# A change to a kernel

A Trainium2 kernel in raw Bass. Each change is traced through the code before it is run; then its result is given, and at the end why.

## The inputs

From the reference program:

~~~python
kernel_name = 'mk_seq_preln_d1_jaxref_r4_d8db09'
~~~

The reference program's inputs, by name, type and shape:

~~~text
L0_attn_x: float32 [8, 1024, 512]
L0_attn_W_to_kv: float32 [128, 512]
L0_attn_W_compress: float32 [64, 128]
L0_attn_ln_gamma: float32 [64]
L0_attn_ln_beta: float32 [64]
L0_attn_W_q_comp: float32 [64, 64]
L0_attn_W_kv_comp: float32 [128, 64]
L0_attn_W_comp2lat: float32 [128, 64]
L0_attn_W_out_res: float32 [512, 128]
L0_attn_b_out_res: float32 [512]
L0_ffn_W1: float32 [2048, 512]
L0_ffn_W2: float32 [512, 2048]
L0_ffn_W3: float32 [2048, 512]
~~~

## The kernel

This version passes the check below. Parts that the changes do not touch are left out, as marked.

~~~python
from collections import namedtuple
from contextlib import ExitStack
import numpy as np
import concourse.bass as bass
from concourse import mybir
F32 = mybir.dt.float32
F32R = mybir.dt.float32r
F16 = mybir.dt.float16
BF16 = mybir.dt.bfloat16
I32 = mybir.dt.int32
ALU = mybir.AluOpType
ACT = mybir.ActivationFunctionType
AX = mybir.AxisListType
NC = 16
NS = 8
NH = 16
NK = NS * NH
EPS = 1e-5
WTK, WCT, WQ, WK, WV, WCL, WOR, GB, BIAS, NSM = 0, 512, 576, 640, 704, 832, 896, 1408, 1410, 1922
HAD, IDN, IDD, MSK, ONE, NCST = 0, 128, 256, 320, 576, 577
SJ = (8, 9, 10, 11, 12, 13, 14, 15, 0, 1, 2, 3, 4, 5, 6, 7)
Tile = namedtuple("Tile", "S T O P E high low PT oh ol")
WFORM = (0, 4, 5, 1, 2, 6, 3)
XPLACE = ((0, 0), (0, 0), (0, 0), (0, 1), (1, 0), (1, 1), (0, 1))
ODD = 42
TILE0 = 19
NSLOT = 57
def slots(s, f):
    z = f - (4 if s == 0 else 3)
    return [(c, z - ODD * c) for c in range(2) if 0 <= z - ODD * c < NSLOT]
SCALE_AT = dict(zip((1, 5, 12, 20, 26, 32, 38, 44, 58, 62, 68, 76, 83, 92), range(2, NH)))
SPLIT_AT = {9 + i: i for i in range(16)}
SPLIT_END = {9 + 4 * i + 4: i for i in range(4)}
SUMS_AT = 6
def one(a):
    return a + 1
def tile_no(a, t):
    return 4 * a + t + 1
def group_no(a, t, g):
    return 12 * (a // 2) + 4 * (a % 2) + t * (1 + a % 2) + g + 1
def groups(a):
    return 1 + a % 2
def pt_no(a, t):
    return 32 * (tile_no(a, t) - 8)
def tile_slot(a, t):
    return TILE0 + (6 + 2 * (a % 2)) * t
def end_slot(a):
    return tile_slot(a, 3) + 7
def gu_no(k, i):
    return 7 * k + i + 1
def xf_no(s, i):
    return 7 * s + ((0, 2, 4, 1, 3, 5, 6)[i] if s == 0 else i) + 1
def xload_no(s, i):
    return 32 * ((3, 2, 2)[i % 3] * (s - 1) + i // 3 + 1)
def d_no(q, t):
    return 8 * q + t + 1
class Waits:
    def __init__(self, engine):
        self.engine, self.known = engine, {}
    def wait_ge(self, sem, value):
        if self.known.get(sem, 0) < value:
            self.engine.wait_ge(sem, value)
            self.known[sem] = value
class Steps:
    def __init__(self, waits, sem):
        self.waits, self.sem, self.n = waits, sem, 0
    def mark(self, instruction):
        instruction.then_inc(self.sem, 1)
        self.n += 1
        return self.n
    def after(self, n):
        self.waits.wait_ge(self.sem, n)
def build_kernel(nc, x, xT, w13, w13t, w2, small, cst, tab, wscr, w2scr, w2tmp, out):
    with ExitStack() as ctx:
        def sb(name, shape, dt):
            return ctx.enter_context(nc.sbuf_tensor(name, shape, dt))
        class S:
            pass
        def sem(name):
            return ctx.enter_context(nc.semaphore(name))
        H = sb("H", [128, 2, 4, 2, 1024], F16)
        W2S = sb("W2S", [128, 2, 4, 2, 512], F16)
        WS = sb("WS", [128, 2, 2, 7, 256], F16)
        XF = sb("XF", [128, 2, 7, 1024], F16)
        XS = sb("XS", [128, 2, 4, 512], F32)
        ring = sb("ring", [128, 16, 512], F32)
        WX = sb("WX", [128, 2048], F32)
        RAW = sb("RAW", [128, 4, 256], F32)
        sc = sb("sc", [128, 256], F32)
        SH = sb("SH", [128, 2, 512], F32)
        p5 = sb("p5", [128, 512], F32)
        tabs = sb("tabs", [128, 1024], F32)
        Q = sb("Q", [128, 512], F32R)
        Kh = sb("Kh", [128, 1024], F32R)
        Kl = sb("Kl", [128, 1024], F32R)
        V = sb("V", [128, 8, 128], F16)
        xraw = sb("xraw", [128, 2, 512], F32)
        xs = sb("xs", [128, 512], F32)
        PB = sb("PB", [128, 1024], F32)
        Ph = sb("Ph", [128, 1024], F16)
        Pl = sb("Pl", [128, 1024], F16)
        PT = sb("PT", [128, 2, 1024], F16)
# ... lines 103 to 118 left out
        XY = ctx.enter_context(nc.psum_tensor("XY", [128, 1024], F32))
        PF = ctx.enter_context(nc.psum_tensor("PF", [128, 4, 512], F32))
        PD = ctx.enter_context(nc.psum_tensor("PD", [128, 2, 512], F32))
        X, Y = XY[:, 0:512], XY[:, 512:1024]
        X16, Y16 = X.bitcast(F16), Y.bitcast(F16)
        WF = WX[:, 0:1792].rearrange("p (f c) -> p f c", f=7)
        dg = WX[:, 1792:2048]
        VT = Q
        G, U = PD[:, 0, :], PD[:, 1, :]
# ... lines 128 to 141 left out
        W2R = [b[:, o:o + 4096].bitcast(F32) for b in (other, w2s) for o in (0, 4096)]
        span = [slice(0, 128), slice(128, 384), slice(384, 768)]
        E0 = [PB[:, s] for s in span] + [hd]
        H0 = [Ph[:, s] for s in span] + [s16[:, 0:512]]
        L0 = [Pl[:, s] for s in span] + [s16[:, 512:1024]]
        PF01, PF23 = (PF[:, i:i + 2, :].rearrange("p a b -> p (a b)") for i in (0, 2))
        def own(a, t):
            o = ((oh, ol), (oh2, ol2))[t % 2]
            if a == 0:
                b = PF[:, t, :]
                return Tile(b, b, b[:, 0:128], b, E0[t], H0[t], L0[t], (PT[:, t % 2, :],), o[0], o[1])
            b = (XY[:, :], PF01, PF23, XY[:, :])[t]
            e, h, l, pt = ((PB2, Ph2, Pl2, PT2), (PB[:, :], Ph[:, :], Pl[:, :], PT))[t % 2]
            u, v = (512, 0) if t == 2 else (0, 512)
            return Tile(b, b[:, v:v + 512], b[:, u:u + 128], b[:, v:v + 512], e, h, l, (pt[:, 0, :], pt[:, 1, :]), o[0], o[1])
        def before(t):
            return (0, group_no(0, 3, 0), group_no(1, 0, 1), group_no(1, 1, 1))[t]
        def col1(a, t, i):
            c = (64, 192)[a] + 4 * t + i
            return st[:, c:c + 1]
        def work(a):
            b = PB2 if a == 1 else PB
            return b[:, 0:256], b[:, 256:512], b[:, 512:1024]
        def lat(a, i):
            return banks(a)[1].rearrange("p (t c) -> p t c", t=4)[:, :, 64 * i:64 * i + 64]
        def banks(a):
            return (PF[:, 0, :], PF[:, 1, :]) if a == 0 else (X, Y)
        had, idn, ones = cs[:, HAD:HAD + 128], cs[:, IDN:IDN + 128], cs[:, ONE:ONE + 1]
        idd, msk = cs[:, IDD:IDD + 64], cs[:, MSK:MSK + 128]
        gam, bet = wsm[:, GB:GB + 1], wsm[:, GB + 1:GB + 2]
        def colt(T, i):
            c = 64 + 8 * (T % 2) + i
            return st[:, c:c + 1]
        def xsrc(a, k):
            if a == 1:
                return XS[:, 1, k, :]
            return SH[:, k - 2, :] if a == 0 and k >= 2 else xraw[:, k % 2, :]
        def xparts(a, k):
            if a == 1 and k % 2:
                return Mh[:, :], Ml[:, :]
            b = slice(0, 512) if a % 2 == 0 and k % 2 == 0 else slice(512, 1024)
            return Kh[:, b], Kl[:, b]
        def home(a, t):
            return t + (4 + a // 2 % 2 * 8 if a % 2 else (0, 8, 16)[a // 2 % 3])
        def tenant(a):
            return a // 2 // (2 if a % 2 else 3)
        def xrow(a, t):
            r = home(a, t)
            return ring[:, r, :] if r < 16 else WX[:, t * 512:(t + 1) * 512]
        def xquarter(s, half, k):
            if s == 0:
                return XS[:, half, 2 * k:2 * k + 2, :].rearrange("p f (t c) -> p f t c", t=4)
            return XS[:, half, :, k * 256:(k + 1) * 256]
        def xblock(s, i):
            return xquarter(s, *XPLACE[i])
        def xpart(s, i, m):
            if s == 0:
                return XF[:, m, i, :].rearrange("p (t f c) -> p f t c", t=4, f=2)
            return staging(i, m).rearrange("p (t c) -> p t c", t=4)
        def staging(i, m):
            return ((Ph[:, :], Pl[:, :]), (PT[:, 0, :], PT[:, 1, :]),
                    tuple(PB[:, h * 512:(h + 1) * 512].bitcast(F16) for h in range(2)))[i % 3][m]
        def parts_taken(a, t):
            return (d_PT, pt_no(a, t) - 32) if pt_no(a, t) > 32 else (p_tr, group_no(1, 3, 1))
        def cuts(w):
            return [(s, min(w, s + 512)) for s in range(0, w, 512)]
        d_small, d_cst, d_tab, d_had = sem("d_small"), sem("d_cst"), sem("d_tab"), sem("d_had")
        d_tmp, d_w2v = sem("d_tmp"), [sem(f"d_w2v{i}") for i in range(2)]
        d_w2 = [sem(f"d_w2{q}") for q in range(4)]
        d_x = [sem(f"d_x{r}") for r in range(20)]
        d_xT = [sem(f"d_xT{k}") for k in range(8)]
        d_n = [sem(f"d_n{h}") for h in range(7)]
        d_raw, d_PT = sem("d_raw"), sem("d_PT")
        d_XF = [sem(f"d_XF{i}") for i in range(3)]
# ... lines 216 to 221 left out
        p_gu, p_d = sem("p_gu"), sem("p_d")
        a_xh, a_wc, a_id, a_cT, a_c0, a_wph = sem("a_xh"), sem("a_wc"), sem("a_id"), sem("a_cT"), sem("a_c0"), sem("a_wph")
        a_nm, a_VT, a_kh, a_k2, a_qh, a_m = sem("a_nm"), sem("a_VT"), sem("a_kh"), sem("a_k2"), sem("a_qh"), sem("a_m")
        a_ex, a_ph, a_PT, a_ol, a_xn = sem("a_ex"), sem("a_ph"), sem("a_PT"), sem("a_ol"), sem("a_xn")
        a_fe, a_sq, a_w2, a_sc, a_wh, a_xf = (sem(f"a_{s}") for s in ("fe", "sq", "w2", "sc", "wh", "xf"))
        a_cb, a_p5, a_sb, a_sc2, a_hi = (sem(f"a_{s}") for s in ("cb", "p5", "silB", "silC", "hi"))
        v_step = sem("v_step")
        v_cc, v_xl, v_wc, v_wf, v_pb, v_wg, v_wp = (sem(f"v_{s}") for s in ("cc", "xl", "wc", "wf", "pb", "wg", "wpl"))
        v_c0 = sem("v_c0")
        v_V, v_rk, v_yk, v_rq, v_xq, v_K, v_Q = (sem(f"v_{s}") for s in ("V", "rk", "yk", "rq", "xq", "K", "Q"))
        v_bn, v_ka, v_kg, v_bb, v_M = (sem(f"v_{s}") for s in ("bn", "ka", "kg", "bb", "M"))
        v_mx, v_pl, v_ri, v_oh, v_o, v_x2, v_xs = (sem(f"v_{s}") for s in ("mx", "pl", "ri", "oh", "o", "x2", "xs"))
        v_sc1, v_g2, v_s2, v_w2, v_wl = (sem(f"v_{s}") for s in ("sc1", "g2", "s2", "w2", "wl"))
        v_t, v_xf = sem("v_t"), sem("v_xf")
        v_c, v_e, v_hE, v_hA, v_lo, v_ev = (sem(f"v_{s}") for s in ("c", "e", "hE", "hA", "lo", "ev"))
        g_bias = sem("g_bias")
        g_dg, g_wm, g_s, g_wl = (sem(f"g_{s}") for s in ("dg", "wm", "s", "wl"))
        block = ctx.enter_context(nc.Block())
        @block.sync
        def _(sp):
            w = Waits(sp)
            def load_x(a):
                if tenant(a):
                    w.wait_ge(d_out[home(a, 0) // 4], 64 * tenant(a))
                elif a == 4:
                    w.wait_ge(a_wh, 2 * NH)
                    w.wait_ge(g_wl, NH)
                    w.wait_ge(v_wl, NH)
                    w.wait_ge(p_wb, NH)
                elif a >= 2:
                    w.wait_ge(v_bb, 1)
                    w.wait_ge(v_M, 1)
                    w.wait_ge(a_m, 4)
                for t in range(4):
                    sp.dma_start(xrow(a, t), x[(a * 4 + t) * 128:(a * 4 + t + 1) * 128, :]).then_inc(d_x[home(a, t)], 16)
            def load_xT(a, k):
                if a > 1:
                    w.wait_ge(v_xl, tile_no(a, k - 2) if k >= 2 else tile_no(a - 1, k + 2))
                sp.dma_start(xsrc(a, k), xT[a, :, k, :]).then_inc(d_xT[4 * a + k if a < 2 else k % 2], 16)
            def norm_rows(h):
                if h >= 7:
                    w.wait_ge(a_nm, 2 * (h - 7) + 2)
                sp.dma_start(rows[:, h % 7, :], w13[:, h, :]).then_inc(d_n[h % 7], 16)
            def load_w2(q):
                sp.dma_start(W2R[q], w2[:, q * 2048:(q + 1) * 2048]).then_inc(d_w2[q], 16)
            def store_half(q):
                w.wait_ge(a_fe, 4 * q + 4)
                sp.dma_start(w2tmp.rearrange("(p b) d -> p (b d)", b=16)[:, q * 2048:(q + 1) * 2048], W2R[q]).then_inc(d_tmp, 16)
            def load_had16():
                w.wait_ge(p_fm, NH)
                sp.dma_start(had, cst[:, NCST:NCST + 128]).then_inc(d_had, 16)
            def load_half(i):
                v = SJ[4 * i]
                w.wait_ge(d_tmp, 64)
                if i >= 2:
                    w.wait_ge(p_fm, NH + 4 * i - 4)
                rows128 = w2tmp.rearrange("(v p) d -> p v d", p=128)
                sp.dma_start(W2R[i % 2].rearrange("p (v d) -> p v d", v=4), rows128[:, v:v + 4, :]).then_inc(d_w2v[i % 2], 16)
            def load_raw(h):
                if h:
                    w.wait_ge(g_wm, 2 * h)
                sp.dma_start(RAW[:, :, :].rearrange("p f c -> p (f c)"), w13t[:, h, :]).then_inc(d_raw, 16)
            def store_forms(h):
                w.wait_ge(a_wh, 2 * h + 2)
                w.wait_ge(g_wl, h + 1)
                w.wait_ge(v_wl, h + 1)
                sp.dma_start(wscr[h], WS[:, h % 2].rearrange("p a b c -> p (a b c)")).then_inc(d_wst[h % 2], 16)
            def load_forms(k):
                h = k % NH
                if k < NH + 2:
                    w.wait_ge(d_wst[h % 2], 16 * 8)
                w.wait_ge(p_gu, gu_no(k - 2, 6))
                sp.dma_start(WS[:, h % 2].rearrange("p a b c -> p (a b c)"), wscr[h]).then_inc(d_wld[h % 2], 16)
            def store_w2(i):
                q = (2, 3, 0, 1)[i]
                w.wait_ge(v_w2, 4 * i + 4)
                sp.dma_start(w2scr[q], W2S[:, q % 2].rearrange("p a b c -> p (a b c)")).then_inc(d_w2st[q % 2], 16)
            def load_w2s(q):
                w.wait_ge(d_w2st[q % 2], 32)
                w.wait_ge(p_d, d_no(q - 2, 7))
                sp.dma_start(W2S[:, q % 2].rearrange("p a b c -> p (a b c)"), w2scr[q % 4]).then_inc(d_w2ld[q % 2], 16)
            def store(s, t):
                a = 2 * s + t // 4
                w.wait_ge(v_ev, d_no(4 * s + 3, t))
                sp.dma_start(out[(s * 8 + t) * 128:(s * 8 + t + 1) * 128, :], xrow(a, t % 4)).then_inc(d_out[home(a, 0) // 4], 16)
            def transposes(a, t):
                ns = 4 * (a % 2) + t + 1
                w.wait_ge(v_pl, group_no(a, t, groups(a) - 1))
                w.wait_ge(p_pv, group_no(a, t, 0) - 1)
                for h in range(2):
                    sp.dma_start_transpose(PT[:, h, 0:ns * 128].rearrange("p (s c) -> p s c", c=128),
                                           (Ph, Pl)[h][:, 0:ns * 128]).then_inc(d_PT, 16)
            def load_form(s, i):
                w.wait_ge(p_gu, gu_no(NH * s - 1, i))
                w.wait_ge(a_xf, xf_no(s, i))
                for m in range(2):
                    if m:
                        w.wait_ge(v_xf, xf_no(s, i))
                    sp.dma_start_transpose(XF[:, m, i, :].rearrange("p (b c) -> p b c", c=128), staging(i, m)).then_inc(d_XF[i % 3], 16)
            def attention(a, slot):
                for t in range(4):
                    if slot == tile_slot(a, t) + 3:
                        transposes(a, t)
                if slot in (0, 1):
                    load_xT(a, slot + 2)
                if slot == 3 and a > 1:
                    load_x(a)
                if slot == ODD - 5 and a + 1 < NC:
                    load_xT(a + 1, 0)
                    load_xT(a + 1, 1)
            sp.dma_start(wsm[:, 0:NSM], small).then_inc(d_small, 16)
            for k in range(4):
                load_xT(0, k)
            sp.dma_start(cs[:, :], cst[:, 0:NCST]).then_inc(d_cst, 16)
            load_x(0)
            for k in range(4):
                load_xT(1, k)
            sp.dma_start(tabs[:, :], tab).then_inc(d_tab, 16)
            load_x(1)
            for q in range(4):
                load_w2(q)
            for h in range(7):
                norm_rows(h)
            load_raw(0)
            store_half(0)
            norm_rows(7)
            norm_rows(8)
            norm_rows(9)
            norm_rows(10)
            store_half(1)
            norm_rows(11)
            norm_rows(12)
            load_raw(1)
            norm_rows(13)
            norm_rows(14)
            norm_rows(15)
            store_half(2)
            store_half(3)
            load_had16()
            load_half(0)
            load_half(1)
            store_forms(0)
            load_raw(2)
            store_forms(1)
            load_xT(2, 0)
            load_xT(2, 1)
            for k in range(NK):
                s, h = divmod(k, NH)
                for j in range(7):
                    if s + 1 < NS:
                        for c, slot in slots(s, 7 * h + j):
                            attention(2 * s + 2 + c, slot)
                    f = 7 * h + j
                    if s + 1 < NS:
                        if f == 105:
                            load_form(s + 1, 0)
                        if f == 106:
                            load_form(s + 1, 1)
                        if f == 108:
                            load_form(s + 1, 2)
                        if f == 110:
                            load_form(s + 1, 3)
                        if f == 111:
                            load_form(s + 1, 4)
                    if s:
                        if f == 0:
                            load_form(s, 5)
                        if f == 2:
                            load_form(s, 6)
                    if s and j == 0 and 1 <= h <= 4:
                        store(s - 1, 2 * h - 2)
                    if s and j == 3 and 1 <= h <= 4:
                        store(s - 1, 2 * h - 1)
                    if j == 2 and k % 4 == 0 and k >= 8:
                        load_w2s(k // 4)
                    if s == 0 and j == 3 and 1 <= h < NH - 1:
                        store_forms(h + 1)
                    if s == 0 and j == 6 and h < NH - 3:
                        load_raw(h + 3)
                    if s == 0 and 7 * h + j in SPLIT_END:
                        i = SPLIT_END[7 * h + j]
                        if i < 2:
                            load_half(i + 2)
                        store_w2(i)
                if NH <= k + 2 < NK:
                    load_forms(k + 2)
            for t in range(8):
                store(NS - 1, t)
            for s in range(NS - 3, NS):
                for a in (2 * s, 2 * s + 1):
                    w.wait_ge(d_out[home(a, 0) // 4], 64 * (tenant(a) + 1))
        @block.tensor
        def _(pe):
            w = Waits(pe)
            xfree = yfree = None
            def cproj(a, k):
                nonlocal xfree
                b, _ = banks(a)
                w.wait_ge(v_xl, tile_no(a, k))
                w.wait_ge(v_wc, 1)
                if k == 0 and a == 1:
                    w.wait_ge(v_pb, 1)
                elif k == 0 and a:
                    w.wait_ge(*xfree)
                h, l = xparts(a, k)
                pe.matmul(b, Wc[:, k, :], h, start=k == 0, stop=False)
                pe.matmul(b, Wc[:, k, :], l, start=False, stop=k == 3).then_inc(p_cp, 1)
                xfree = (a_cT, one(a))
            def latent(a):
                nonlocal yfree
# ... lines 432 to 462 left out
            def scores(a, t):
                nonlocal xfree, yfree
                ns = 4 * (a % 2) + t + 1
                W = max(256, ns * 128)
# ... lines 467 to 570 left out
            def hadamard(i, free=None):
                if free:
                    w.wait_ge(*free)
                elif i >= 2:
                    w.wait_ge(a_fe, i - 1)
                if i in (10, 11):
# ... lines 577 to 598 left out
            def sums():
                w.wait_ge(v_g2, 2)
                w.wait_ge(a_xn, 3)
                pe.matmul(G[:, 0:2], ones.broadcast_to([128, 128]), st[:, 2:4], start=True, stop=True).then_inc(p_g2, 1)
            def product(k, i):
                s, h = divmod(k, NH)
                bank = PF[:, (k % 2, 3, k % 2, 1 - k % 2, k % 2, 2, k % 2)[i], :]
                if h == 0 and s == 0:
                    w.wait_ge(v_xf, xf_no(s, i))
                elif h == 0:
                    w.wait_ge(d_XF[i % 3], xload_no(s, i))
                if i == 0:
# ... lines 611 to 739 left out
            pv1(1, 3, 0)
            pv1(1, 3, 1)
            outp1(1, 2)
            w.wait_ge(a_fe, NH)
            xtrans1(0, 0)
            outp1(1, 3)
            xtrans1(0, 1)
            xtrans1(0, 2)
            xtrans1(0, 3)
            w.wait_ge(v_x2, 8)
            xtrans1(1, 0)
            xtrans1(1, 1)
            xtrans1(1, 2)
            xtrans1(1, 3)
            for k in range(NK):
                s, h = divmod(k, NH)
                for i in range(7):
                    product(k, i)
                    if i in (1, 3, 5, 6):
                        down(4 * k + (1, 3, 5, 6).index(i) - 1)
                    f = 7 * h + i
                    if s + 1 < NS:
                        for c, slot in slots(s, f):
                            attention(2 * s + 2 + c, slot)
                    if s == 0 and f in SCALE_AT:
                        scale_rows(SCALE_AT[f])
                    if k == SUMS_AT // 7 and i == SUMS_AT % 7:
                        sums()
                    if s == 0 and f in SPLIT_AT:
                        hadamard2(SPLIT_AT[f])
            for i in (-1, 0, 2, 1, 3, *range(4, 16)):
                down(4 * NK + i)
        @block.scalar
        def _(ac):
            w = Waits(ac)
            def conv(a, k):
                if a < 2:
                    w.wait_ge(d_xT[4 * a + k], 16)
                else:
                    w.wait_ge(d_xT[k % 2], 16 * (2 * a + k // 2 - 2))
                if a == 0 and k >= 2:
                    w.wait_ge(p_cp, tile_no(0, k - 2))
                elif a == 1 and k % 2 == 0:
                    w.wait_ge(p_cp, tile_no(0, 3) if k == 0 else tile_no(1, k - 2))
                elif a == 1 and k == 3:
                    w.wait_ge(p_cp, tile_no(1, 1))
                elif a > 1:
                    w.wait_ge(p_cp, tile_no(a, k) - (1 if a % 2 else 2))
                    w.wait_ge(p_sc, tile_no(a - 1, 3))
                ac.activation(xparts(a, k)[0], xsrc(a, k), ACT.Copy).then_inc(a_xh, 1)
            def latent(a):
                w.wait_ge(p_cp, tile_no(a, 3))
                if a > 1:
                    w.wait_ge(v_pl, group_no(a - 1, 3, groups(a - 1) - 1))
                if a > 2 and a % 2 == 0:
                    w.wait_ge(p_gu, gu_no(NH * (a // 2 - 1), 6))
                ac.activation(work(a)[2], banks(a)[0], ACT.Copy).then_inc(a_cT, 1)
            def latent2(a):
                w.wait_ge(p_ct, one(a))
                if a > 1:
                    w.wait_ge(v_pl, group_no(a - 1, 3, groups(a - 1) - 1))
                ac.activation(work(a)[0].rearrange("p (t c) -> p t c", t=4), lat(a, 0), ACT.Copy).then_inc(a_c0, 1)
            def values(a):
                w.wait_ge(p_vt, one(a))
                if a:
                    w.wait_ge(p_pj, one(a) - 1)
                    w.wait_ge(p_sc, tile_no(a - 1, 3))
                ac.activation(VT[:, :], banks(a)[0].bitcast(F16)[:, 0:512], ACT.Copy, scale=1.0 / 256).then_inc(a_VT, 1)
            def rope_k(a):
                pos = a % 2 * 512
                h = Kh[0:64, pos:pos + 512]
                w.wait_ge(v_rk, one(a))
                if a:
                    w.wait_ge(p_sc, tile_no(a - 1, 3))
                p = PB2 if a == 1 else PB
                ac.activation(h, p[0:64, 0:512], ACT.Copy).then_inc(a_kh, 1)
                w.wait_ge(a_kh, one(a))
                ac.activation(Kh[64:128, pos:pos + 512], h.bitcast(F32), ACT.Copy).then_inc(a_k2, 1)
            def rope_q(a):
                p = PB2 if a == 1 else PB
                w.wait_ge(v_rq, one(a))
                ac.activation(Q[64:128, :], p[64:128, 0:512], ACT.Copy).then_inc(a_qh, 1)
# ... lines 822 to 832 left out
            def parts_o(a, t, h, l):
                w.wait_ge(v_oh, tile_no(a, t))
                ac.activation(l[0:64, :], h[0:64, :].bitcast(F32), ACT.Copy).then_inc(a_ol, 1)
# ... lines 836 to 853 left out
            def norms(h, i):
                w.wait_ge(d_n[h % 7], 16 * (h // 7 + 1))
                c = 96 + i * 16 + h
                r = rows[:, h % 7, i * 512:(i + 1) * 512]
                ac.activation(r, r, ACT.Square, accum_out=st[:, c:c + 1]).then_inc(a_nm, 1)
# ... lines 859 to 866 left out
            def high1(a, t):
                f, n, width = own(a, t), tile_no(a, t), (4 * a + t + 1) * 128
                w.wait_ge(a_ex, n)
                if a:
                    w.wait_ge(p_tr, before(t))
                for s, e in cuts(width):
                    ac.activation(f.high[:, s:e], f.E[:, s:e], ACT.Copy, scale=4096.0).then_inc(a_ph, 1)
            def trans1(a, t, g):
                f = own(a, t)
                k = 2 * (min(4 * a + t + 1, 4 * g + 4) - 4 * g) * 128
                w.wait_ge(p_tr, group_no(a, t, g))
                w.wait_ge(p_pv, before(t) if a else max(0, t - 1))
                ac.activation(f.PT[g][:, 0:k], f.T.bitcast(F16)[:, 0:k], ACT.Copy).then_inc(a_PT, 1)
            def parts_o1(a, t):
                f = own(a, t)
                w.wait_ge(v_oh, tile_no(a, t))
                ac.activation(f.ol[0:64, :], f.oh[0:64, :].bitcast(F32), ACT.Copy).then_inc(a_ol, 1)
            def xtrans1(a, t):
                w.wait_ge(p_xt, tile_no(a, t))
                w.wait_ge(v_xl, 8)
                ac.activation(XS[:, a, :, t * 128:(t + 1) * 128], ((G, U), (X, Y))[a][t % 2].rearrange("p (j c) -> p j c", j=4),
                              ACT.Copy).then_inc(a_xn, 1)
            def square2(q):
                w.wait_ge(d_w2[q], 16)
                if q:
                    w.wait_ge(a_sq, q)
                ac.activation(junk[:, 0:2048], W2R[q], ACT.Square, accum_out=afs[:, 66 + q:67 + q]).then_inc(a_sq, 1)
            def hadamard(i):
                w.wait_ge(p_fm, i + 1)
                w.wait_ge(a_sq, i // 4 + 1)
                ac.activation(W2R[i // 4][:, i % 4 * 512:(i % 4 + 1) * 512], (G, U)[i % 2], ACT.Copy).then_inc(a_fe, 1)
# ... lines 898 to 904 left out
            def scale_rows(h):
                w.wait_ge(p_wb, h + 1)
                w.wait_ge(g_wm, 2 * h)
                ac.activation(sc[:, :], (G, U, Y)[min(h, 2)][:, 0:256], ACT.Copy).then_inc(a_sc, 1)
            def forms_high(h, part):
# ... lines 910 to 917 left out
            def tokens_high(s, i):
                rows = v_xs if s else a_xn
                if i in (0, 3):
                    w.wait_ge(rows, tile_no(2 * s, 3))
                elif i == 5:
                    w.wait_ge(rows, tile_no(2 * s + 1, 3))
                else:
                    w.wait_ge(v_t, 4 * s + {1: 1, 4: 2, 2: 3, 6: 4}[i])
                if s == 0:
                    w.wait_ge(a_nm, 2 * NH)
                elif i >= 3:
                    w.wait_ge(d_XF[i % 3], xload_no(s, i - 3))
                elif i == 0:
                    w.wait_ge(d_PT, pt_no(2 * s + 1, 3))
                elif i == 1:
                    w.wait_ge(p_pv, group_no(2 * s + 1, 3, 1))
                else:
                    w.wait_ge(v_pl, group_no(2 * s + 1, 3, 1))
                ac.activation(xpart(s, i, 0), xblock(s, i), ACT.Copy).then_inc(a_xf, 1)
            def copy_b(k):
                w.wait_ge(p_gu, gu_no(k, 0))
                w.wait_ge(v_hA, k)
                ac.activation(PF[:, 1 - k % 2, :], PF[:, k % 2, :], ACT.Copy).then_inc(a_cb, 1)
            def copy_p5(k):
                w.wait_ge(p_gu, gu_no(k, 1))
                w.wait_ge(v_e, k)
                ac.activation(p5[:, :], PF[:, 3, :], ACT.Copy).then_inc(a_p5, 1)
            def silu(k, i):
                w.wait_ge(p_gu, gu_no(k, (3, 5)[i]))
                w.wait_ge(a_hi, k)
                w.wait_ge(v_lo, k)
                ac.activation(SH[:, i, :], PF[:, (1 - k % 2, 2)[i], :], ACT.Silu, scale=afs[:, k % NH:k % NH + 1]).then_inc((a_sb, a_sc2)[i], 1)
            def high(k):
                q = k // 4
                w.wait_ge(v_hA, k + 1)
                w.wait_ge(v_hE, k + 1)
                if q >= 2:
                    w.wait_ge(p_d, d_no(q - 2, 7))
                ac.activation(H[:, q % 2, k % 4, 0, :], SH[:, :, :].rearrange("p i c -> p (i c)"), ACT.Copy).then_inc(a_hi, 1)
# ... lines 957 to 1084 left out
            tokens_high(0, 0)
            forms_high(1, 0)
            forms_high(1, 1)
            xtrans1(1, 0)
            xtrans1(1, 1)
            tokens_high(0, 3)
            xtrans1(1, 2)
            xtrans1(1, 3)
            def fill(k, j):
                s, h = divmod(k, NH)
                f = 7 * h + j
                if s + 1 < NS:
                    for c, slot in slots(s, f):
                        attention(2 * s + 2 + c, slot)
                if s == 0 and f in SCALE_AT:
                    scale_rows(SCALE_AT[f])
                if s == 0 and f in SPLIT_AT:
                    split2(SPLIT_AT[f])
                if s + 1 < NS:
                    if f == 96:
                        tokens_high(s + 1, 0)
                    if f == 103:
                        tokens_high(s + 1, 1)
                    if f == 105:
                        tokens_high(s + 1, 2)
                    if f == 108:
                        tokens_high(s + 1, 3)
                    if f == 109:
                        tokens_high(s + 1, 4)
                    if f == 111:
                        tokens_high(s + 1, 5)
                if s and f == 1:
                    tokens_high(s, 6)
            for k in range(NK):
                s, h = divmod(k, NH)
                split = s == 0 and 1 <= h < NH - 1
                if k:
                    high(k - 1)
                    if k % 4 == 0:
                        fill(k - 1, 6)
                copy_b(k)
                if k == 0:
                    for i in (1, 4, 2, 5):
                        tokens_high(0, i)
                if split:
                    forms_high(h + 1, 0)
                fill(k, 0)
                copy_p5(k)
                if split:
                    forms_high(h + 1, 1)
                fill(k, 1)
                fill(k, 2)
                silu(k, 0)
                if k == 0:
                    tokens_high(0, 6)
                fill(k, 3)
                fill(k, 4)
                silu(k, 1)
                fill(k, 5)
                if k % 4 < 3:
                    fill(k, 6)
            high(NK - 1)
        @block.vector
        def _(ve):
            w = Waits(ve)
            sv = Steps(w, v_step)
            def newton(v, y, t, steps, k):
                for _ in range(steps):
                    sv.after(k)
                    k = sv.mark(ve.tensor_tensor(t, y, y, ALU.mult))
                    sv.after(k)
                    k = sv.mark(ve.tensor_tensor(t, t, v, ALU.mult))
                    sv.after(k)
                    k = sv.mark(ve.scalar_tensor_tensor(y, t, 1.5, y, ALU.add, ALU.mult))
                return k
            def guess(v, y, ti, k):
                sv.after(k)
                k = sv.mark(ve.tensor_scalar(ti, v.bitcast(I32), 1, None, ALU.logical_shift_right))
                sv.after(k)
                sv.mark(ve.tensor_scalar(v, v, -0.5, None, ALU.mult))
                return sv.mark(ve.tensor_scalar(y.bitcast(I32), ti, -1.0, 1597463007.0, ALU.mult, ALU.add))
            def power(dst, src, mul, add, s, k):
                sv.after(k)
                k = sv.mark(ve.tensor_scalar(s, src, mul, add, ALU.mult, ALU.add))
                sv.after(k)
                return ve.tensor_scalar(dst.bitcast(I32), s, 23, None, ALU.logical_shift_left)
            def conv(a, k):
                h, l = xparts(a, k)
                w.wait_ge(a_xh, tile_no(a, k))
                if a == 0 and k >= 2:
                    w.wait_ge(p_cp, tile_no(0, k - 2))
                elif a > 1:
                    w.wait_ge(p_cp, tile_no(a, k) - (1 if a % 2 else 2))
                ve.tensor_tensor(l, xsrc(a, k), h.bitcast(F32), ALU.subtract).then_inc(v_xl, 1)
            def xstats(a, ts):
                for t in ts:
# ... lines 1181 to 1186 left out
            def latent_sum(a):
                c3 = work(a)[0].rearrange("p (t c) -> p t c", t=4)
                w.wait_ge(a_c0, one(a))
                ve.tensor_tensor(c3, lat(a, 1), c3, ALU.add).then_inc(v_c0, 1)
            def squares(a):
                c0b, c1b, _ = work(a)
                w.wait_ge(v_c0, one(a))
                k = sv.mark(ve.tensor_tensor(c1b, c0b, c0b, ALU.mult))
                sv.after(k)
                return sv.mark(ve.tensor_reduce(st[:, 40:44], c1b.rearrange("p (t c) -> p t c", t=4), AX.X, ALU.add))
# ... lines 1197 to 1204 left out
            def norm1_root(a):
                k = newton(st[:, 48:52], st[:, 52:56], st[:, 56:60], 3, kept["norm1"])
                sv.after(k)
                kept["norm1"] = sv.mark(ve.tensor_scalar(st[:, 52:56], st[:, 52:56], 256.0, None, ALU.mult))
# ... lines 1209 to 1221 left out
            def half_of(i):
                return slice(0, 64) if i else slice(64, 128)
# ... lines 1224 to 1236 left out
            def rope_sum(a, i):
                b = PB2 if a == 1 else PB
                p = b[half_of(i), 0:512]
                w.wait_ge((v_xq, v_yk)[i], 2 * one(a))
                ve.tensor_tensor(p, p, b[half_of(i), 512:1024], ALU.add).then_inc((v_rq, v_rk)[i], 1)
# ... lines 1242 to 1265 left out
            def low(a, t):
                T, width = tile_no(a, t), (4 * (a % 2) + t + 1) * 128
                for g, (s, e) in enumerate(cuts(width)):
                    w.wait_ge(a_ph, group_no(a, t, g))
                    w.wait_ge(*parts_taken(a, t))
                    ve.scalar_tensor_tensor(Pl[:, s:e], PB[:, s:e], 4096.0, Ph[:, s:e], ALU.mult, ALU.subtract).then_inc(v_pl, 1)
                w.wait_ge(a_ex, T)
                if T > 2:
                    w.wait_ge(v_x2, T - 2)
                k = sv.mark(ve.tensor_scalar(colt(T - 1, 2), colt(T - 1, 1), float(2 ** 20), None, ALU.mult))
                sv.after(k)
                ve.reciprocal(colt(T - 1, 2), colt(T - 1, 2)).then_inc(v_ri, 1)
            def parts_o(a, t, b, h, l):
                w.wait_ge(p_pv, group_no(a, t, groups(a) - 1))
                ve.tensor_copy(h[:, :], b).then_inc(v_oh, 1)
                w.wait_ge(v_oh, tile_no(a, t))
                ve.tensor_tensor(l[64:128, :], b[0:64, :], h[0:64, :].bitcast(F32), ALU.subtract).then_inc(v_o, 1)
# ... lines 1283 to 1290 left out
            def norm2(a):
                sv.after(kept["x2"])
                if a:
                    w.wait_ge(v_xs, 4 * a)
                for t in range(4):
                    k = sv.mark(ve.bn_aggr(st[:, 184 + 2 * t:186 + 2 * t], st[:, 160 + 6 * t:166 + 6 * t]))
                sv.after(k)
                var = st[:, 184:192].rearrange("p (t c) -> p t c", t=4)[:, :, 1]
                k = sv.mark(ve.tensor_scalar(st[:, 80:84], var, EPS, None, ALU.add))
                kept["norm2"] = guess(st[:, 80:84], st[:, 84:88], sti[:, 4:8], k)
            def norm2_root(a):
                k = newton(st[:, 80:84], st[:, 84:88], st[:, 88:92], 3, kept["norm2"])
                sv.after(k)
                kept["norm2"] = sv.mark(ve.tensor_scalar(st[:, 84:88], st[:, 84:88], 512.0, None, ALU.mult))
            def xnorm(a, t):
                sv.after(kept["norm2"])
                w.wait_ge(v_xf, 7 * (a // 2))
                ve.tensor_scalar(XS[:, a % 2, t, :], xrow(a, t), st[:, 184 + 2 * t:185 + 2 * t], st[:, 84 + t:85 + t],
                                 ALU.subtract, ALU.mult).then_inc(v_xs, 1)
            kept = {}
            def attention(a, slot):
                if slot < 4:
                    conv(a, slot)
                if slot == 6:
                    latent_sum(a)
                if slot == 7:
                    kept["squares"] = squares(a)
                    xstats(a, (0, 1))
                if slot == 8:
                    kept["stats"] = xstats(a, (2, 3))
                if slot == 9:
                    norm1(a)
                if slot == 10:
                    norm1_root(a)
                if slot == 11:
                    norm1_parts(a)
                if slot == 14:
                    rope(a, 1)
                if slot == 15:
                    rope_sum(a, 1)
                    rope(a, 0)
                if slot == 16:
                    rope_low(a, 1)
                    rope_sum(a, 0)
                if slot == 17:
                    rope_low(a, 0)
                for t in range(4):
                    at = slot - tile_slot(a, t)
                    if at == 7:
                        outp(a, t)
                    if at == 0:
                        maxima(a, t)
                    if at == 2:
                        low(a, t)
                    if at == 4 + groups(a):
                        parts_o(a, t, X[:, 0:128], oh, ol)
                    if slot == end_slot(a) + 3 + t:
                        xnorm(a, t)
                if slot == end_slot(a) + 1:
                    norm2(a)
                if slot == end_slot(a) + 2:
                    norm2_root(a)
            def max1(a, t):
                f, W = own(a, t), (4 * a + t + 1) * 128
                d = f.S[:, W - 128:W]
                w.wait_ge(p_sc, tile_no(a, t))
                k = sv.mark(ve.tensor_tensor(d, d, msk, ALU.add))
                sv.after(k)
                k = sv.mark(ve.tensor_reduce(col1(a, t, 1), f.S[:, 0:W], AX.X, ALU.max))
                sv.after(k)
                ve.tensor_scalar(col1(a, t, 0), col1(a, t, 1), -0.125, None, ALU.mult).then_inc(v_mx, 1)
            def low1(a, t):
                f = own(a, t)
                for g, (s, e) in enumerate(cuts((4 * a + t + 1) * 128)):
                    w.wait_ge(a_ph, group_no(a, t, g))
                    if a:
                        w.wait_ge(p_tr, before(t))
                    ve.scalar_tensor_tensor(f.low[:, s:e], f.E[:, s:e], 4096.0, f.high[:, s:e], ALU.mult, ALU.subtract).then_inc(v_pl, 1)
                k = sv.mark(ve.tensor_scalar(col1(a, t, 2), col1(a, t, 1), float(2 ** 20), None, ALU.mult))
                sv.after(k)
                ve.reciprocal(col1(a, t, 2), col1(a, t, 2)).then_inc(v_ri, 1)
            def parts_o1(a, t):
                f, n = own(a, t), tile_no(a, t)
                w.wait_ge(p_pv, group_no(a, t, groups(a) - 1))
                if n > 2:
                    w.wait_ge(p_op, n - 2)
                ve.tensor_copy(f.oh[:, :], f.O).then_inc(v_oh, 1)
                w.wait_ge(v_oh, n)
                ve.tensor_tensor(f.ol[64:128, :], f.O[0:64, :], f.oh[0:64, :].bitcast(F32), ALU.subtract).then_inc(v_o, 1)
            def outp1(a, t):
                f, n, xt = own(a, t), tile_no(a, t), xrow(a, t)
                w.wait_ge(p_op, n)
                w.wait_ge(v_ri, n)
                w.wait_ge(g_bias, n)
                ve.scalar_tensor_tensor(xt, f.P, col1(a, t, 2), xt, ALU.mult, ALU.add).then_inc(v_x2, 1)
                w.wait_ge(v_x2, n)
                kept["x2"] = sv.mark(ve.bn_stats(st[:, 160 + 6 * t:166 + 6 * t], xt))
# ... lines 1388 to 1458 left out
            def forms_low(h):
                w.wait_ge(a_wh, 2 * h + 2)
                ve.tensor_tensor(WS[:, h % 2, 1, 4:7, :], WF[:, 4:7, :], WS[:, h % 2, 0, 4:7, :], ALU.subtract).then_inc(v_wl, 1)
            def tokens_low(s, i):
                w.wait_ge(a_xf, xf_no(s, i))
                ve.tensor_tensor(xpart(s, i, 1), xblock(s, i), xpart(s, i, 0), ALU.subtract).then_inc(v_xf, 1)
# ... lines 1465 to 1471 left out
            def sum_c(k):
                w.wait_ge(p_gu, gu_no(k, 2))
                w.wait_ge(a_p5, k + 1)
                w.wait_ge(a_sc2, k)
                ve.tensor_tensor(PF[:, 2, :], PF[:, k % 2, :], p5[:, :], ALU.add).then_inc(v_c, 1)
            def sum_e(k):
                w.wait_ge(p_gu, gu_no(k, 4))
                ve.tensor_tensor(PF[:, 3, :], PF[:, k % 2, :], p5[:, :], ALU.add).then_inc(v_e, 1)
            def hidden(k, i):
                if i:
                    w.wait_ge(a_sc2, k + 1)
                    w.wait_ge(v_e, k + 1)
                else:
                    w.wait_ge(a_sb, k + 1)
                    w.wait_ge(p_gu, gu_no(k, 6))
                h = k % NH
                ve.scalar_tensor_tensor(SH[:, i, :], PF[:, (k % 2, 3)[i], :], afs[:, 16 + h:17 + h], SH[:, i, :], ALU.mult,
                                        ALU.mult).then_inc((v_hA, v_hE)[i], 1)
            def low_part(k):
                q = k // 4
                w.wait_ge(a_hi, k + 1)
                w.wait_ge(v_hA, k + 1)
                w.wait_ge(v_hE, k + 1)
                ve.tensor_tensor(H[:, q % 2, k % 4, 1, :], SH[:, :, :].rearrange("p i c -> p (i c)"), H[:, q % 2, k % 4, 0, :],
                                 ALU.subtract).then_inc(v_lo, 1)
# ... lines 1497 to 1627 left out
            tokens_low(0, 5)
            def fill(k, j):
                s, h = divmod(k, NH)
                if s + 1 < NS:
                    for c, slot in slots(s, 7 * h + j):
                        attention(2 * s + 2 + c, slot)
                f = 7 * h + j
                if s == 0:
                    if f == SUMS_AT - 2:
                        scales(4, NH, 2)
                        sums()
                    if f == SUMS_AT + 2:
                        scale2()
                    if f in SPLIT_AT:
                        split2(SPLIT_AT[f])
                if s + 1 < NS:
                    if f == 97:
                        tokens_low(s + 1, 0)
                    if f == 102:
                        tokens_sum(s + 1, 1)
                    if f == 103:
                        tokens_sum(s + 1, 4)
                    if f == 104:
                        tokens_low(s + 1, 1)
                        tokens_sum(s + 1, 2)
                    if f == 106:
                        tokens_low(s + 1, 2)
                    if f == 109:
                        tokens_low(s + 1, 3)
                    if f == 110:
                        tokens_low(s + 1, 4)
                        tokens_sum(s + 1, 6)
                if s:
                    if f == 0:
                        tokens_low(s, 5)
                    if f == 2:
                        tokens_low(s, 6)
            for k in range(NK):
                s, h = divmod(k, NH)
                if k:
                    hidden(k - 1, 0)
                    if k % 4 == 0:
                        fill(k - 1, 6)
                    low_part(k - 1)
                fill(k, 0)
                fill(k, 1)
                if s == 0 and 1 <= h < NH - 1:
                    forms_low(h + 1)
                if k:
                    out_rows((k - 1) // 4 - 1, 2 * ((k - 1) % 4) + 1)
                sum_c(k)
                if k == 0:
                    tokens_sum(0, 6)
                fill(k, 2)
                fill(k, 3)
                sum_e(k)
                if k == 0:
                    tokens_low(s, 6)
                fill(k, 4)
                hidden(k, 1)
                out_rows(k // 4 - 1, 2 * (k % 4))
                fill(k, 5)
                if k % 4 < 3:
                    fill(k, 6)
            hidden(NK - 1, 0)
            out_rows(NK // 4 - 2, 7)
            low_part(NK - 1)
            for t in range(8):
                out_rows(NK // 4 - 1, t)
        @block.gpsimd
        def _(gp):
            w = Waits(gp)
            def bias(a, ts):
                for t in ts:
                    w.wait_ge(v_bn, tile_no(a, t))
                    w.wait_ge(v_bb, 1)
                    gp.tensor_tensor(xrow(a, t), xrow(a, t), bb[:, :], ALU.add).then_inc(g_bias, 1)
            def diagonals(h):
                w.wait_ge(v_sc1, 1 if h < 4 else 2)
                w.wait_ge(d_cst, 16)
                w.wait_ge(p_wb, h)
                for i in range(2):
                    c = 128 + i * 16 + h
                    gp.tensor_scalar(dg[:, i * 128:(i + 1) * 128], idn, st[:, c:c + 1], None, ALU.mult).then_inc(g_dg, 1)
            def forms(h):
                w.wait_ge(a_sc, h + 1)
                w.wait_ge(d_raw, 16 * (h + 1))
                w.wait_ge(a_wh, 2 * h)
                w.wait_ge(v_wl, h)
                w.wait_ge(g_wl, h)
                for i in range(2):
                    u, v = (b[:, 2 * i:2 * i + 2, :].rearrange("p f (k c) -> p (f k) c", k=2) for b in (RAW, WF))
                    f = sc[:, i * 128:(i + 1) * 128].unsqueeze(1).broadcast_to([128, 4, 128])
                    gp.tensor_tensor(v, u, f, ALU.mult).then_inc(g_wm, 1)
                w.wait_ge(g_wm, 2 * h + 2)
                gp.tensor_tensor(WF[:, 4, :], WF[:, 2, :], WF[:, 3, :], ALU.add).then_inc(g_s, 1)
                w.wait_ge(g_s, 4 * h + 1)
                gp.tensor_tensor(WF[:, 2, :], WF[:, 0, :], WF[:, 2, :], ALU.subtract).then_inc(g_s, 1)
                gp.tensor_tensor(WF[:, 5, :], WF[:, 4, :], WF[:, 0, :], ALU.subtract).then_inc(g_s, 1)
                w.wait_ge(g_s, 4 * h + 3)
                gp.tensor_tensor(WF[:, 6, :], WF[:, 1, :], WF[:, 5, :], ALU.subtract).then_inc(g_s, 1)
            def forms_low(h):
                w.wait_ge(a_wh, 2 * h + 1)
                gp.tensor_tensor(WS[:, h % 2, 1, 0:4, :], WF[:, 0:4, :], WS[:, h % 2, 0, 0:4, :], ALU.subtract).then_inc(g_wl, 1)
            def attention(a, slot):
                if slot in (8, 9):
                    bias(a, (2 * slot - 16, 2 * slot - 15))
            bias(0, range(4))
            bias(1, range(4))
            diagonals(0)
            diagonals(1)
            forms(0)
            forms_low(0)
            forms(1)
            diagonals(2)
            forms_low(1)
            for k in range(NK):
                s, h = divmod(k, NH)
                for j in range(7):
                    f = 7 * h + j
                    if s + 1 < NS:
                        for c, slot in slots(s, f):
                            attention(2 * s + 2 + c, slot)
                    if s == 0:
                        if j == 0 and 1 <= h < NH - 1:
                            forms_low(h + 1)
                        if j == 1 and h < NH - 3:
                            diagonals(h + 3)
                        if j == 2 and h < NH - 2:
                            forms(h + 2)
# ... lines 1758 to 1769 left out
def kernel(L0_attn_x, L0_attn_W_to_kv, L0_attn_W_compress, L0_attn_ln_gamma, L0_attn_ln_beta, L0_attn_W_q_comp,
# ... lines 1771 to 1774 left out
    x = a(L0_attn_x).reshape(NC * 512, 512)
    xT = x.reshape(NC, 512, 4, 128).transpose(0, 3, 2, 1)
    w13 = np.stack([a(w).reshape(NH, 128, 512).transpose(1, 0, 2) for w in (L0_ffn_W1, L0_ffn_W3)], 2)
    w13 = w13.reshape(128, NH, 1024)
# ... lines 1779 to 1789 left out
    cst, tab = constants()
    arrays = {"x": x, "xT": xT, "w13": w13, "w13t": w13t, "w2": w2, "small": small, "cst": cst, "tab": tab}
    arrays = {k: np.ascontiguousarray(v) for k, v in arrays.items()}
    nc = bacc.Bacc("TRN2", target_bir_lowering=False, num_devices=1)
    aps = {k: nc.dram_tensor(k, v.shape, mybir.dt.from_np(v.dtype), kind="ExternalInput").ap() for k, v in arrays.items()}
    out = nc.dram_tensor("out", (NC * 512, 512), F32, kind="ExternalOutput").ap()
    wscr = nc.dram_tensor("wscr", (NH, 128, 3584), F16, kind="Internal").ap()
    w2tmp = nc.dram_tensor("w2tmp", (2048, 512), F32, kind="Internal").ap()
    w2scr = nc.dram_tensor("w2scr", (4, 128, 4096), F16, kind="Internal").ap()
# ... lines 1799 to 1802 left out
~~~

## The check

Each version is built for the chip and then run in the instruction-level simulator with its race detector on. The run must end, and the outputs must be finite and agree with the reference within bounds. A version can fail by a data race, a semaphore race, a deadlock, NaN or inf, wrong values, a read of memory that it has not written, or a refusal by the build. The simulator fills memory that was never written with NaN and refuses most reads of bytes that still belong to an earlier tile.

## Change 1, to the kernel above

~~~diff
--- before.py
+++ after.py
@@ -24,7 +24,7 @@
 XPLACE = ((0, 0), (0, 0), (0, 0), (0, 1), (1, 0), (1, 1), (0, 1))
 ODD = 42
 TILE0 = 19
-NSLOT = 57
+NSLOT = 73
 def slots(s, f):
     z = f - (4 if s == 0 else 3)
     return [(c, z - ODD * c) for c in range(2) if 0 <= z - ODD * c < NSLOT]
@@ -54,6 +54,9 @@
     return 32 * ((3, 2, 2)[i % 3] * (s - 1) + i // 3 + 1)
 def d_no(q, t):
     return 8 * q + t + 1
+def norm2_slots(a):
+    e = end_slot(a)
+    return (e + 1, e + 2, e + 3, e + 4, e + 5, e + 6) if a % 2 else (62, 64, 65, 66, 70, 72)
 class Waits:
     def __init__(self, engine):
         self.engine, self.known = engine, {}
@@ -175,7 +178,13 @@
         def xsrc(a, k):
             if a == 1:
                 return XS[:, 1, k, :]
+            if a >= 4 and k >= 2:
+                return RAW[:, :, :].rearrange("p f c -> p (f c)")[:, (k - 2) * 512:(k - 1) * 512]
             return SH[:, k - 2, :] if a == 0 and k >= 2 else xraw[:, k % 2, :]
+        def xT_loaded(a, k):
+            if a < 2:
+                return d_xT[4 * a + k], 16
+            return (d_xT[k % 2], 16 * (2 * a + k // 2 - 2)) if a < 4 else (d_xT[4 + k], 16 * (a - 2))
         def xparts(a, k):
             if a == 1 and k % 2:
                 return Mh[:, :], Ml[:, :]
@@ -255,9 +264,12 @@
                 for t in range(4):
                     sp.dma_start(xrow(a, t), x[(a * 4 + t) * 128:(a * 4 + t + 1) * 128, :]).then_inc(d_x[home(a, t)], 16)
             def load_xT(a, k):
-                if a > 1:
+                if a >= 4:
+                    w.wait_ge(v_xl, tile_no(a - 1, 3))
+                    w.wait_ge(g_wm, 2 * NH)
+                elif a > 1:
                     w.wait_ge(v_xl, tile_no(a, k - 2) if k >= 2 else tile_no(a - 1, k + 2))
-                sp.dma_start(xsrc(a, k), xT[a, :, k, :]).then_inc(d_xT[4 * a + k if a < 2 else k % 2], 16)
+                sp.dma_start(xsrc(a, k), xT[a, :, k, :]).then_inc(xT_loaded(a, k)[0], 16)
             def norm_rows(h):
                 if h >= 7:
                     w.wait_ge(a_nm, 2 * (h - 7) + 2)
@@ -322,13 +334,13 @@
                 for t in range(4):
                     if slot == tile_slot(a, t) + 3:
                         transposes(a, t)
-                if slot in (0, 1):
+                if slot in (0, 1) and a <= 4:
                     load_xT(a, slot + 2)
                 if slot == 3 and a > 1:
                     load_x(a)
                 if slot == ODD - 5 and a + 1 < NC:
-                    load_xT(a + 1, 0)
-                    load_xT(a + 1, 1)
+                    for k in range(2 if a <= 3 else 4):
+                        load_xT(a + 1, k)
             sp.dma_start(wsm[:, 0:NSM], small).then_inc(d_small, 16)
             for k in range(4):
                 load_xT(0, k)
@@ -392,7 +404,7 @@
                         store(s - 1, 2 * h - 2)
                     if s and j == 3 and 1 <= h <= 4:
                         store(s - 1, 2 * h - 1)
-                    if j == 2 and k % 4 == 0 and k >= 8:
+                    if j == 2 and k % 4 == 1 and k >= 8:
                         load_w2s(k // 4)
                     if s == 0 and j == 3 and 1 <= h < NH - 1:
                         store_forms(h + 1)
@@ -773,10 +785,7 @@
         def _(ac):
             w = Waits(ac)
             def conv(a, k):
-                if a < 2:
-                    w.wait_ge(d_xT[4 * a + k], 16)
-                else:
-                    w.wait_ge(d_xT[k % 2], 16 * (2 * a + k // 2 - 2))
+                w.wait_ge(*xT_loaded(a, k))
                 if a == 0 and k >= 2:
                     w.wait_ge(p_cp, tile_no(0, k - 2))
                 elif a == 1 and k % 2 == 0:
@@ -1118,11 +1127,11 @@
             for k in range(NK):
                 s, h = divmod(k, NH)
                 split = s == 0 and 1 <= h < NH - 1
+                if k and k % 4 == 0:
+                    fill(k - 1, 6)
+                copy_b(k)
                 if k:
                     high(k - 1)
-                    if k % 4 == 0:
-                        fill(k - 1, 6)
-                copy_b(k)
                 if k == 0:
                     for i in (1, 4, 2, 5):
                         tokens_high(0, i)
@@ -1344,11 +1353,11 @@
                         low(a, t)
                     if at == 4 + groups(a):
                         parts_o(a, t, X[:, 0:128], oh, ol)
-                    if slot == end_slot(a) + 3 + t:
+                    if slot == norm2_slots(a)[2 + t]:
                         xnorm(a, t)
-                if slot == end_slot(a) + 1:
+                if slot == norm2_slots(a)[0]:
                     norm2(a)
-                if slot == end_slot(a) + 2:
+                if slot == norm2_slots(a)[1]:
                     norm2_root(a)
             def max1(a, t):
                 f, W = own(a, t), (4 * a + t + 1) * 128
@@ -1668,8 +1677,9 @@
                     hidden(k - 1, 0)
                     if k % 4 == 0:
                         fill(k - 1, 6)
+                fill(k, 0)
+                if k:
                     low_part(k - 1)
-                fill(k, 0)
                 fill(k, 1)
                 if s == 0 and 1 <= h < NH - 1:
                     forms_low(h + 1)
~~~

### Trace

1. Hunks in order.
 - `NSLOT` 57 → 73: attention slots per chunk on every engine.
 - `norm2_slots(a)`: odd chunks keep `end_slot+1..+6`; even chunks get (62, 64, 65, 66, 70, 72).
 - `xsrc`: for a >= 4 and k >= 2 the x^T piece goes to `RAW` (F32, 1024 columns) instead of `xraw`. `xT_loaded`: semaphore and value, `d_xT[4+k]` for a >= 4.
 - `load_xT`: for a >= 4 it waits `v_xl >= tile_no(a-1, 3)` and `g_wm >= 2*NH`.
 - Sync `attention`: pieces 2 and 3 at slots 0, 1 only for a <= 4; at slot ODD-5 = 37 two pieces if a <= 3, else four.
 - `load_w2s` moves from k % 4 == 0 to k % 4 == 1.
 - Scalar `conv` waits through `xT_loaded`.
 - Scalar loop: `fill(k-1, 6)` and `copy_b(k)` before `high(k-1)`.
 - Vector `attention`: `norm2`, `norm2_root`, `xnorm` on the new slots.
 - Vector loop: `fill(k, 0)` before `low_part(k-1)`.

2. Slot arithmetic. For s = 0, z = f - 4; for s > 0, z = f - 3; f runs 0..111. c = 0 uses slots z = 0..72. c = 1 uses z - 42, at most 65 (s = 0) or 66. Even chunks: last new slot 72 falls at f = 76 or 75, in range. Odd chunks: `end_slot` = 19 + 24 + 7 = 50, so slots 51..56, z = 93..98, in range. Every norm slot is reached once.

3. Does an odd chunk overwrite the even chunk's statistics before the later `norm2`? Even `norm2` reads `st[:, 160:184]` at z = 62. The odd chunk's `outp` comes at slots 26, 34, 42, 50, so z = 68, 76, 84, 92; its body is left out, but it starts after z = 62. The even `xnorm` calls at z = 65, 66, 70, 72 read `st[:, 184:192]` and `st[:, 84:88]`, rewritten by odd `norm2` at z = 93. `xstats` of the odd chunk runs at z = 49, 50 and its columns are not printed, so that point stays unknown. `kept["x2"]` at z = 62 is still the even chunk's mark, as the odd `outp` is later.

4. Do consumers of `XS` half 0 still get it in time? `tokens_high(s+1, 0)` is at f = 96 and waits `v_xs >= tile_no(2s+2, 3)`; the last even `xnorm` is issued at f = 75 or 76. The WAR side is held by `w.wait_ge(v_xf, 7 * (a // 2))`. Closed.

5. Count of `xT_loaded` for a >= 4. `d_xT[4+k]` receives 16 from `load_xT(1, k)`, then 16 per chunk from a = 4. For a = 4 the value is 32 = 16*(4-2). For a = 15: 13 increments of 16 = 208 = 16*13. Each load waits for the previous chunk's `v_xl`, so two loads do not share a count in flight. Closed by the numbers.

6. Is each piece loaded for each chunk? Chunk 4: pieces 0, 1 from a = 3 at slot 37; pieces 2, 3 at its own slots 0, 1 through `a <= 4`. Chunk 5 gets `load_xT(5, 0..3)` from a = 4 (a = 4 is not <= 3), and slots 0, 1 are skipped for it. No piece is missing.

7. When can the new `g_wm >= 2*NH` = 32 be met, and where does the sync engine ask for it? The first call is `load_xT(4, 0)`, from `attention(3, 37)`. Chunk 3 is c = 1 of s = 0: slot = f - 4 - 42 = f - 46, so slot 37 is f = 83, that is h = 11, j = 6. In that iteration the sync loop calls `attention` first, and only afterwards reaches `if s == 0 and j == 6 and h < NH - 3: load_raw(h + 3)`.

8. `load_raw` calls issued by then: 0, 1, 2 in the prologue, then h = 0..10 at j = 6 give 3..13. That is 14 loads, so `d_raw` can reach 14*16 = 224. `load_raw(14)` is the h = 11, j = 6 call behind the wait; `load_raw(15)` is at f = 90.

9. Increments of `g_wm`: only `forms(h)` on gpsimd, two for each h. Before its first instruction `forms(h)` has `w.wait_ge(d_raw, 16 * (h + 1))`. `forms(13)` needs 224 and is allowed, bringing `g_wm` to 28. `forms(14)`, at h = 12, j = 2, needs `d_raw >= 240`, which only `load_raw(14)` supplies. So `g_wm` stops at 28.

10. Can something else free the cycle? The `Waits` wrapper skips a wait only if the known value is already at least 32; before f = 83 the largest `g_wm` value waited for on sync is 2*13 = 26 from `load_raw(13)`, so the wait is emitted. The sync block is printed in full, and no other printed instruction increments `d_raw`. The printed gpsimd stream must pass `forms(14)` to get to 30 and `forms(15)` for 32. A wait on the sync sequencer holds what is behind it on that sequencer, DMAs included. The cycle: sync waits for `g_wm` 32, gpsimd waits for `d_raw` 240, and the DMA for 240 sits behind sync's wait. It does not depend on timing.

11. Would the old code have passed this point? It waited `v_xl >= tile_no(3, k + 2)` at f = 83, with chunk 3's `conv` at slots 2 and 3 (f = 48, 49) long issued, so the closure of the cycle is due to the added `g_wm` line. The calls for a >= 5 come at s >= 1, when all forms are over; only the a = 4 call at f = 83 is too early.

12. Remaining places. Scalar loop: `copy_b(k)` waits `p_gu >= gu_no(k, 0)` and `v_hA >= k`. `hidden(k-1, 0)` on vector precedes both fills. The copy reads PF bank k%2 and writes bank 1-k%2; `high(k-1)` reads `SH`, untouched by it. `silu(k, 0)`, the next writer of `SH`, still waits `a_hi >= k` and `v_lo >= k`. Whether PE needs `a_hi` before `product(k, 0)` lies in left-out lines of `product` and `down`; nothing is claimed.

13. Vector loop: `low_part(k-1)` after `fill(k, 0)`; the scalar's `fill(k, 0)` comes after `high(k-1)`, which needs only `v_hA` and `v_hE`, given before. At the boundary the scalar's `fill(k-1, 6)` precedes `high(k-1)`, as it did. No printed cycle.

14. `load_w2s` at k = 9, 13, ...: it waits `p_d >= d_no(q-2, 7)` for q = 2, 3, and its readers wait inside `down`, left out. `RAW` as destination is 1024 F32 columns, two 512 pieces, legal for the DMA and as the scalar's and vector's SBUF source.

15. Weighing. The unknown `xstats` columns and the hidden PE waits are only possibilities. The wait of `load_xT(4, 0)` for `g_wm` 32 ahead of `load_raw(14)` and `load_raw(15)` in the same queue is certain on every schedule, and is met in the first super-step, f = 83. The forecast is that the run stops in a deadlock, sync stuck at `g_wm` 28 of 32 and gpsimd at `d_raw` 224 of 240.

Verdict before the run: it deadlocks (chance of passing: 2 in 100).

### Result

The version deadlocked.

~~~text
DeadlockException: Deadlock detected!
simulate(): machine quiescent with 45 timeline(s) still parked — deadlock:
  core 0 I-13589: parked on SemWait { wait: SyncWait { sync_type: semaphore, id: 233, ant_name: Some("v_oh"), wait_mode: sem_ge_imm, wait_value: Some(15), wait_reg: None }, receive_overhead_ns: 8 }
  core 0 I-17300: parked on SemWait { wait: SyncWait { sync_type: semaphore, id: 173, ant_name: Some("p_pv"), wait_mode: sem_ge_imm, wait_value: Some(22), wait_reg: None }, receive_overhead_ns: 7 }
  core 0 I-22866: parked on SemWait { wait: SyncWait { sync_type: semaphore, id: 146, ant_name: Some("d_raw"), wait_mode: sem_ge_imm, wait_value: Some(240), wait_reg: None }, receive_overhead_ns: 8 }
  core 0 I-260: parked on SemWait { wait: SyncWait { sync_type: semaphore, id: 252, ant_name: Some("g_wm"), wait_mode: sem_ge_imm, wait_value: Some(32), wait_reg: None }, receive_overhead_ns: 0 }
  core 0 I-2750: parked on SemWait { wait: SyncWait { sync_type: semaphore, id: 147, ant_name: Some("d_PT"), wait_mode: sem_ge_imm, wait_value: Some(224), wait_reg: None }, receive_overhead_ns: 29 }
[cut]
~~~

## Trying a fix

Steps 7 to 10 found it: I-260 is sync parked on `g_wm` 32, I-22866 gpsimd on `d_raw` 240; the message is cut. Pieces 0 and 1 go to `xraw`, so only k >= 2, which overwrites `RAW`, needs that wait.

~~~diff
--- before.py
+++ after.py
@@ -267,5 +267,6 @@
                 if a >= 4:
                     w.wait_ge(v_xl, tile_no(a - 1, 3))
-                    w.wait_ge(g_wm, 2 * NH)
+                    if k >= 2:
+                        w.wait_ge(g_wm, 2 * NH)
                 elif a > 1:
                     w.wait_ge(v_xl, tile_no(a, k - 2) if k >= 2 else tile_no(a - 1, k + 2))
~~~

At f = 83 `load_xT(4, 0)` and `load_xT(4, 1)` now wait only for `v_xl`, so `load_raw(14)` and `load_raw(15)` can be issued. The `RAW` pieces of chunk 4 come at f = 3 and 4 of s = 1, behind both, and still wait for all `forms`. The counts of `d_xT` do not change. The remaining risk is a second fault: the columns of `xstats` before the later `norm2`, or the left-out waits of `product` and `down`. Chance of passing: 80 in 100.

The patched version passed the check.

The run bears out the forecast. The patch cures the fault: every `load_xT` into `RAW` keeps the wait for `g_wm`, and the loads into `xraw` never needed it. Only the added wait on pieces 0 and 1 is taken back, and the printed lines show no second place to mend. The patched version was not run on a chip. Each other hunk passed only together with the rest, so none is proven alone.

## Why change 1 failed

The rule comes from the code's order: a queue must not wait for a count that needs a load it issues later. The kernel before the change kept it, since `load_xT` waited there only for `v_xl`. The Trainium skill's page on debugging hangs names an unsatisfiable set of semaphore waits as a usual cause of a hang, and its DMA page places DMA waits on the issuing sequencer. A chip would hang too; not run.

The trace in hindsight. The trace's forecast was right, and steps 7 to 10 decided it.

Step 13 is false twice. "the scalar's `fill(k-1, 6)` precedes `high(k-1)`, as it did": before the change `high(k-1)` came first, and the diff reverses the two. "`high(k-1)`, which needs only `v_hA` and `v_hE`": for q >= 2 it also waits for `p_d >= d_no(q - 2, 7)`.

Steps 3, 12 and 14 left doubts on left-out lines: the `xstats` columns, the PE's waits, the readers in `down`. The patched version keeps all those edits and passes the check, so none of them fails it there. No second fault was asserted.

To carry over. When a wait for a producer's count is added to a queue, list the loads that the producer still needs to reach that count and check that none is issued later on that same queue. A plain load can go without the wait if it needs it neither for its source, nor for its destination buffer, nor to keep two loads from sharing a count in flight, and if nothing behind it on that queue relies on it.
